# A change to a kernel

A Trainium2 kernel in raw Bass. Each change is traced through the code before it is run; then its result is given, and at the end why.

## The inputs

From the reference program:

~~~python
kernel_name = 'mk_metaformer_d4_conv_nchw512_r4_8f98a1'
~~~

The reference program's inputs, by name, type and shape:

~~~text
x: float32 [2, 128, 48, 48]
L0_conv_gn_w: float32 [128]
L0_conv_gn_b: float32 [128]
L0_conv_qkv_w: float32 [384, 128, 3, 3]
L0_conv_qkv_b: float32 [384]
L0_conv_scale: float32 [8]
L0_conv_out_w: float32 [128, 128, 3, 3]
L0_conv_out_b: float32 [128]
L0_ffn_gate_w: float32 [128, 8]
L0_ffn_w1: float32 [8, 128, 512]
L0_ffn_b1: float32 [8, 512]
L0_ffn_w2: float32 [8, 512, 128]
L0_ffn_b2: float32 [8, 128]
L0_ffn_ln_g: float32 [128]
L0_ffn_ln_b: float32 [128]
L1_conv_Wq: float32 [16, 128]
L1_conv_bq: float32 [16]
L1_conv_Wk: float32 [16, 128]
L1_conv_bk: float32 [16]
L1_conv_Wv: float32 [128, 128]
L1_conv_bv: float32 [128]
L1_ffn_Wr: float32 [128, 8]
L1_ffn_br: float32 [8]
L1_ffn_W1: float32 [8, 128, 512]
L1_ffn_b1: float32 [8, 512]
L1_ffn_W2: float32 [8, 512, 128]
L1_ffn_b2: float32 [8, 128]
L2_conv_conv_w: float32 [32, 128, 1, 1]
L2_conv_conv_b: float32 [32]
L2_conv_conv_k_w: float32 [1, 2, 1, 1]
L2_conv_conv_k_b: float32 [1]
L2_conv_conv_k2_w: float32 [1, 2, 1, 1]
L2_conv_conv_k2_b: float32 [1]
L2_conv_conv_kernel_w: float32 [25, 1, 1, 1]
L2_conv_conv_kernel_b: float32 [25]
L2_conv_conv_kernel2_w: float32 [9, 1, 1, 1]
L2_conv_conv_kernel2_b: float32 [9]
L2_conv_adap_bias: float32 [32]
L2_conv_atrous_bias: float32 [32]
L2_conv_fuse_w: float32 [128, 64, 1, 1]
L2_conv_fuse_b: float32 [128]
L2_ffn_weight: float32 [128, 128]
L2_ffn_bias: float32 [128]
L3_conv_dw_w: float32 [128, 1, 3, 3]
L3_conv_dw_b: float32 [128]
L3_conv_bn1_g: float32 [128]
L3_conv_bn1_b: float32 [128]
L3_conv_bn1_m: float32 [128]
L3_conv_bn1_v: float32 [128]
L3_conv_pw_w: float32 [128, 128, 1, 1]
L3_conv_pw_b: float32 [128]
L3_conv_bn2_g: float32 [128]
L3_conv_bn2_b: float32 [128]
L3_conv_bn2_m: float32 [128]
L3_conv_bn2_v: float32 [128]
L3_ffn_router_w: float32 [128, 8]
L3_ffn_w1: float32 [8, 128, 256]
L3_ffn_w2: float32 [8, 256, 128]
L3_ffn_w3: float32 [8, 128, 256]
~~~

## The kernel

This version passes the check below. Parts that the changes do not touch are left out, as marked.

~~~python
import math
import concourse.bass as bass
from concourse import mybir
from concourse.alu_op_type import AluOpType as ALU
from contextlib import ExitStack
F32 = mybir.dt.float32
F32R = mybir.dt.float32r
BF16 = mybir.dt.bfloat16
I32 = mybir.dt.int32
ACT = mybir.ActivationFunctionType
AX = mybir.AxisListType
ds = bass.ds
B, C, H, W = 2, 128, 48, 48
ROWS = B * H
TR = 8
T = TR * W
NT = ROWS // TR
# ... lines 18 to 20 left out
CH = T // 128
PW = W + 2
PF = W + 4
NH, DH = 8, 16
E = 8
QY, QX = 3, 8
WY, WX = QY + 6, QX + 6
KEYS = WY * WX
NQ = QY * QX
SPI = H // QY
NBLK = W // QX
HG = NH // 2
VA = HG * DH + 1
# ... lines 34 to 36 left out
PARTS = {1: 2, 2: 3}
JUDGED = C + E
TILES = {top: (top * (NTOK // PARTS[top]) + E * 127) // 128 for top in (1, 2)}
SLOTS = {top: -(-TILES[top] // GROUP) * GROUP for top in (1, 2)}
# ... lines 41 to 43 left out
    def __init__(self, engine, semaphore):
        self.engine, self.semaphore, self.count = engine, semaphore, 0
# ... lines 46 to 50 left out
    def __init__(self, columns):
        self.at, n = {}, 0
        for name, width in columns:
            self.at[name] = (n, width)
            n += width
        self.width = n
# ... lines 57 to 60 left out
    ("earlier", 128), ("tile_number", SLOTS[2]), ("order", E), ("lower", E * E),
# ... lines 62 to 74 left out
    def __init__(self, nc, name):
        self.nc, self.name, self.sems, self.ctx = nc, name, [], ExitStack()
    def sb(self, name, shape, dt=F32):
        return self.ctx.enter_context(self.nc.sbuf_tensor(f"{self.name}_{name}", shape, dt))
    def ps(self, name, shape=(128, 512), dt=F32):
        return self.ctx.enter_context(self.nc.psum_tensor(f"{self.name}_{name}", list(shape), dt))
# ... lines 81 to 91 left out
def rows48(ap):
    return ap.rearrange("p (r w) -> p r w", w=W)
# ... lines 94 to 99 left out
def layer_norm(nc, P, name, X, eps, out, loads=()):
    HELD = 4
# ... lines 102 to 106 left out
        normed = [s.sb(f"normed{u}", [128, CH, C]) for u in range(HELD)]
        turned = [s.ps(f"turned{u}") for u in range(2)]
# ... lines 109 to 189 left out
def group_norm(nc, P, XN, high, low, full, weights, weights_high, weights_low, weights_loaded, tables, tables_rounded, tables_loaded, clears, cleared):
    with Stage(nc, "gn") as s:
# ... lines 192 to 195 left out
        var, shifted, inv, rstd, gain, shift, drop = (
            s.sb(n, [128, B]) for n in ("var", "shifted", "inv", "rstd", "gain", "shift", "drop"))
# ... lines 198 to 203 left out
        with nc.Block() as block:
# ... lines 205 to 259 left out
            def _(act):
                act.wait_ge(weights_loaded, 32)
                act.activation(weights_high, weights, ACT.Copy).then_inc(weights_split, 1)
                act.wait_ge(inv_ready, 1)
                act.activation(rstd[:, :], inv[:, :], ACT.Sqrt).then_inc(rstd_ready, 1)
# ... lines 265 to 294 stand in the diff
        conv_ready, conv_used, skipped, step = map(s.sem, ("conv_ready", "conv_used", "skipped", "step"))
        squared, summed, inv_ready, factor_ready, scaled = (
            [s.sem(f"{n}{m}") for m in range(2)] for n in ("squared", "summed", "inv_ready", "factor_ready", "scaled"))
        prepared, weights_rounded, weights_split = map(s.sem, ("prepared", "weights_rounded", "weights_split"))
        zeroed = [s.sem(f"zeroed{k}") for k in range(QS)]
        queries_loaded = [s.sem(f"queries_loaded{k}") for k in range(QS)]
        parts_rounded, parts_split, keys_rounded, keys_split, values_staged = map(
            s.sem, ("parts_rounded", "parts_split", "keys_rounded", "keys_split", "values_staged"))
        scored, exped, v_turned, v_ready, mixed_ready, sums_inverted, own_ready, normed_ready, o_turned, o_stored, strip_rounded, strip_split = map(
            s.sem, ("scored", "exped", "v_turned", "v_ready", "mixed_ready", "sums_inverted", "own_ready", "normed_ready",
# ... lines 305 to 310 stand in the diff
        def rows_of(t):
            return slice(t * TR, (t + 1) * TR)
# ... lines 313 to 317 left out
        def windows(image, n):
            at = n % UPS * 2
            first, second = (min(max(bx * QX - 3, 0), W - WX) for bx in (at, at + 1))
# ... lines 321 to 332 left out
        with nc.Block() as block:
            @block.sync
            def _(sp):
                for k in range(STRIPS):
                    if k < QS:
                        sp.wait_ge(zeroed[k], 1)
                    else:
                        sp.wait_ge(scored, (k - QS + 1) * UPS)
                    sp.wait_ge(parts_split, k + 1)
# ... lines 342 to 347 stand in the diff
                    pool.tensor_tensor(X[:, rows_of(t), :], X[:, rows_of(t), :], V[:, rows_of(t), :], ALU.add).then_inc(skipped, 1)
                def split_queries(k):
                    pool.wait_ge(parts_rounded, k + 1)
                    pool.tensor_tensor(parts[k % 2][:, 1, :], strip_of(Q, k), parts[k % 2][:, 0, :], ALU.subtract).then_inc(parts_split, 1)
                def stage(n):
                    u = n % HELD
                    pool.wait_ge(keys_rounded, n + 1)
                    pool.tensor_tensor(held(keys[u][:, 1, :, :]), windows(K, n), held(keys[u][:, 0, :, :]), ALU.subtract).then_inc(keys_split, 1)
# ... lines 356 to 375 left out
                for n in range(HELD, UNITS):
                    stage(n)
                    k = n // UPS
                    if n % UPS == 0 and k <= 9:
                        pool.wait_ge(weights_rounded, 1)
                        pool.tensor_tensor(wout_low[:, k - 1, :], wout[:, k - 1, :], wout_high[:, k - 1, :], ALU.subtract).then_inc(weights_split, 1)
                    if n % UPS == 1 and k + 2 < STRIPS:
                        split_queries(k + 2)
                    if n % UPS == 1 and k >= 2:
# ... lines 385 to 390 stand in the diff
                    b, i = t // TB, t % TB
                    for k in range(first, last):
                        tap, w, x = into[k]
                        row = b * PW + i * TR + tap // 3
# ... lines 395 to 450 left out
                def convolve_out(t):
                    b, i = t // TB, t % TB
                    pe.wait_ge(strip_split, b * SPI + min(i * TR + TR, H - 1) // QY + 1)
                    if t >= 2:
                        pe.wait_ge(out_used, t - 1)
                    for k, (tap, w, x) in enumerate(out_of):
                        row = b * PW + i * TR + tap // 3
                        last = pe.matmul(rows48(scores[t % 2][:, 0:T]), w[:, tap, :], x[:, row:row + TR, tap % 3:tap % 3 + W],
                                         start=k == 0, stop=k == len(out_of) - 1)
                    last.then_inc(out_ready, 1)
# ... lines 461 to 468 left out
                for n in range(UNITS + 2):
# ... lines 470 to 472 left out
                    if 1 <= n <= UNITS:
                        weigh(n - 1)
                    if n >= 2:
# ... lines 476 to 483 stand in the diff
                def evacuate(t, c):
                    act.wait_ge(conv_ready, t * 3 + c + 1)
                    act.activation(images[c][:, rows_of(t), :], rows48(conv[c][:, 0:T]), ACT.Identity, bias=P("qkv_b", first=c, width=1)).then_inc(conv_used, 1)
                def root(m, t):
                    act.wait_ge(inv_ready[m], t + 1)
                    act.activation(squares[m][:, :, :], factor[m][:, :, :], ACT.Sqrt, scale=P("channel_scale")).then_inc(factor_ready[m], 1)
                def round_queries(k):
                    act.wait_ge(scaled[0], (k * QY + QY - 1) // TR + 1)
                    if k >= 2:
                        act.wait_ge(queries_loaded[(k - 2) % QS], ((k - 2) // QS + 1) * 16 * NH)
# ... lines 494 to 509 left out
                for n in range(UNITS):
# ... lines 511 to 514 left out
                    act.activation(probs[u][:, :, :, :].rearrange("k g p q -> k (g p q)"), scores[u][0:KEYS, 0:2 * NH * NQ], ACT.Exp).then_inc(exped, 1)
                    act.wait_ge(v_turned, n + 1)
                    act.activation(columns[u][:, :, :, 0:VA - 1].rearrange("k g p f -> k (g p) f"),
                                   turned_v[u][0:KEYS, 0:2 * C].rearrange("k (r f) -> k r f", f=VA - 1), ACT.Copy).then_inc(v_ready, 1)
                    if n == 0:
                        act.activation(wout_high, wout[:, :, :], ACT.Copy).then_inc(weights_rounded, 1)
                    if n % UPS == 0 and k + 2 < STRIPS:
                        round_queries(k + 2)
# ... lines 523 to 528 stand in the diff
                def square(m, t):
                    dve.wait_ge(conv_used, t * 3 + m + 1)
                    dve.tensor_tensor(squares[m][:, :, :], images[m][:, rows_of(t), :], images[m][:, rows_of(t), :], ALU.mult).then_inc(squared[m], 1)
                def invert(m, t):
                    dve.wait_ge(summed[m], t + 1)
                    link(dve.tensor_scalar(factor[m][:, :, :], rows48(lengths[m][:, 0:T]), 1e-6, None, ALU.add))
                    dve.reciprocal(factor[m][:, :, :], factor[m][:, :, :]).then_inc(inv_ready[m], 1)
# ... lines 536 to 577 left out
                for n in range(UNITS + 2):
                    if HELD <= n + 2 < UNITS:
                        round_keys(n + 2)
                    if 1 <= n <= UNITS:
# ... lines 582 to 590 stand in the diff
        for number, program in enumerate(programs):
            self.advance(number, program)
    def advance(self, number, program):
# ... lines 594 to 596 left out
    def run(self, until=math.inf):
        while self.due:
            entry = min(self.due, key=lambda entry: entry[0:2])
            if entry[0] >= until:
                return
            self.due.remove(entry)
            self.advance(*entry[1:])
    def alongside(self, program, until):
        for time in program:
            self.run(min(time, until))
        self.run(until)
class Engines:
    def __init__(self, **programs):
# ... lines 610 to 622 stand in the diff
    TP = NP // CH
    tiles = TILES[top]
    groups = SLOTS[top] // G
# ... lines 626 to 628 left out
    SENT = 1.3 * NP * top
    COST = 1.45 if gated_unit else 1.95
    led = lead.parts if lead else 0
    turned_banks = lead.banks if lead else 2
    norm_at = [lead.norm_at + TP * lead.gap * b for b in range(led)] + [(lead.end + 1.0 if lead else 0.0) + 26.0 * b for b in range(parts - led)]
# ... lines 634 to 639 stand in the diff
    MOVES = NP * top
    PACED = 2 * (parts - 1) * MOVES
    first_move = lead.sends_from if lead else 0
    def begun(move):
        return first_move + move * (parts * tiles - 5 - first_move) // PACED
    def fetched_at(b, i):
        if b == parts - 1:
            return expert_at[b] + tiles * COST + 6.0 + i * SENT / TP
        return max(expert_at[b + 1] + 6.0, expert_at[0] + begun((parts - 1 + b) * MOVES + i * MOVES // TP) * COST) + 2.0
    s = Stage(nc, name)
    both = range(parts)
    outputs = 2 if second else 1
    XIN, RING, HELD = 3, 4, 3
# ... lines 653 to 656 left out
    x_in, xg, own, gated, h, y, turned, x_turned, pre, out = ([] for _ in range(10))
    def allocate(b, sb):
        rows[b] = sb(f"{name}_rows{b}", [128, NP, JUDGED])
        if top == 2:
            others[b] = sb(f"{name}_others{b}", [128, NP, C])
        stats[b] = sb(f"{name}_stats{b}", [128, NP, 6])
        total[b], apart[b], squared[b], var[b], shifted[b], inv_var[b], best[b], behind[b], summed[b] = (
            sb(f"{name}_{n}{b}", [128, NP]) for n in ("total", "apart", "squared", "var", "shifted", "inv_var", "best", "behind", "summed"))
        rstd[b], scale[b], shift[b] = ([sb(f"{name}_{n}{m}{b}", [128, NP]) for m in range(outputs)] for n in ("rstd", "scale", "shift"))
        logits[b], below_peak[b], left[b], near[b], place[b] = (
            sb(f"{name}_{n}{b}", [128, NP, E]) for n in ("logits", "below_peak", "left", "near", "place"))
        pick[b] = [sb(f"{name}_pick{k}{b}", [128, NP, E]) for k in range(top)]
        peak[b], weight[b], slot[b] = ([sb(f"{name}_{n}{k}{b}", [128, NP]) for k in range(top)] for n in ("peak", "weight", "slot"))
        slot_at[b] = [sb(f"{name}_slot_at{k}{b}", [128, NP], I32) for k in range(top)]
        counted[b] = sb(f"{name}_counted{b}", [128, NP + 1, E], BF16)
        tiles_of[b], starts[b], ends[b] = (sb(f"{name}_{n}{b}", [128, E]) for n in ("tiles_of", "starts", "ends"))
        lower[b] = sb(f"{name}_lower{b}", [128, E, E])
        past[b] = sb(f"{name}_past{b}", [1, groups * G, E])
        passed[b] = sb(f"{name}_passed{b}", [1, groups * G])
        code[b] = sb(f"{name}_code{b}", [1, groups])
        codes[b] = sb(f"{name}_codes{b}", [1, groups], I32)
    def banks(for_turned, for_out):
        turned[:], out[:] = for_turned, for_out
    rows_turned, rows_copied, x_turned_ready, xg_ready, own_ready, pre_ready, gate_ready, h_ready, out_ready, y_ready, back_turned, added = map(
        s.sem, ("rows_turned", "rows_copied", "x_turned_ready", "xg_ready", "own_ready", "pre_ready", "gate_ready", "h_ready",
                "out_ready", "y_ready", "back_turned", "added"))
    measured, root_in, root_out, scale_ready, tokens_ready, kept_ready, picked, ranked, slots_ready, codes_ready, exp_in, exp_out, landed, mixing, step = (
# ... lines 684 to 689 left out
    fetched = [[s.sem(f"fetched{b}{i}") for i in range(TP)] for b in both]
    def per_token(ap):
# ... lines 692 to 699 stand in the diff
        return g // groups * tiles + min((g % groups + 1) * G, tiles)
    def expert_of(engine, b):
# ... lines 702 to 707 left out
        def expert(m):
            first = next(iter(held))
            return (held[first] >> (3 * (m - first * G))) & (E - 1)
        return load, expert
    def tensor_program(pe):
        def part(b):
            for t in range(TP):
                yield norm_at[b] + t * gap[b]
# ... lines 716 to 722 stand in the diff
                for j in range(CH):
                    last = pe.matmul(turned[n % 2][:, j * JUDGED:(j + 1) * JUDGED], chunk(X, n * CH + j), judge[:, :], start=True, stop=True)
                last.then_inc(rows_turned, 1)
# ... lines 726 to 731 stand in the diff
                                 start=False, stop=n == NP - 1)
            last.then_inc(ranked[b], 1)
            load, expert = expert_of(pe, b)
            for r in range(-2, tiles + 2):
                yield expert_at[b] + r * COST
                n = b * tiles + r
                if 0 <= r + 2 < tiles:
                    g, a = b * groups + (r + 2) // G, (r + 2) % G
                    if a == 0:
                        pe.wait_ge(x_loaded[g % XIN], g // XIN * 16 + 16)
                    if n >= 0:
# ... lines 743 to 748 stand in the diff
                        pe.wait_ge(h_ready, n - 2 + 1)
                    for c in range(4):
                        last = pe.matmul(pre[n % 2][:, c * 128:(c + 1) * 128], own[n % RING][:, c * 128:(c + 1) * 128], xg[n % RING][:, :],
# ... lines 752 to 1007 left out
    def gpsimd_program(pool):
# ... lines 1009 to 1015 left out
        def fetch(b, n, k):
            if n == 0 and k == 0:
                last = (b + 1) * groups
                pool.wait_ge(landed[b], 16 * NP * top)
# ... lines 1020 to 1023 left out
        def moves():
            yield sent_at
# ... lines 1026 to 1035 stand in the diff
                if i < PACED // 2:
                    send(1 + i // MOVES, n, k)
# ... lines 1038 to 1044 left out
    def sync_program(sp):
        def fetch(b):
            for i in range(groups):
                yield expert_at[b] + max((i - 2) * G, i * 0.1 - 2) * COST
                g = b * groups + i
                if i == 0:
                    sp.wait_ge(landed[b], 16 * NP * top)
                if g >= XIN:
                    sp.wait_ge(x_turned_ready, until(g - XIN))
                sp.dma_start(x_in[g % XIN][:, :, :], of_group(slots[b], i)).then_inc(x_loaded[g % XIN], 16)
        def store(b):
            for i in range(groups):
                yield expert_at[b] + (i + 1) * G * COST + 5
                g = b * groups + i
                sp.wait_ge(y_ready, until(g))
# ... lines 1060 to 1066 stand in the diff
                      gpsimd=gpsimd_program(nc.gpsimd), sync=sync_program(nc.sync))
    def finish():
        with s:
            for b in range(led, parts):
                allocate(b, lambda n, shape, dt=F32: s.ctx.enter_context(nc.sbuf_tensor(n, shape, dt)))
            x_in[:] = [s.sb(f"x_in{u}", [128, G, C]) for u in range(XIN)]
            xg[:] = [s.sb(f"xg{u}", [128, 128]) for u in range(RING)]
            own[:] = [s.sb(f"own{u}", [128, OWN]) for u in range(RING)]
            if gated_unit:
                gated[:] = [s.sb(f"gated{u}", [128, HID]) for u in range(HELD)]
            h[:] = [s.sb(f"h{u}", [128, HID]) for u in range(HELD)]
            y[:] = [s.sb(f"y{u}", [128, G, C]) for u in range(2)]
            turned[:], out[:], x_turned[:], pre[:] = ([s.ps(f"{n}{u}") for u in range(2)] for n in ("turned", "out", "x_turned", "pre"))
            with nc.Block() as block:
                @block.tensor
                def _(pe):
                    engines.tensor.run()
                @block.scalar
                def _(act):
                    engines.scalar.run()
                @block.vector
                def _(dve):
                    engines.vector.run()
                @block.gpsimd
                def _(pool):
                    engines.gpsimd.run()
                @block.sync
# ... lines 1094 to 1100 stand in the diff
    GS = B * GROUPS
    PIECES = 5
    PC = 512
    VC = C + 2
    STK = 112
    LOW_K, LOW_Q = 64, 96
    SCORES = 2
    RING = 6
    with Stage(nc, "at") as s:
        q, k = (s.sb(n, [STK, NTOK], F32R) for n in ("q", "k"))
        high = [s.sb(f"high{m}", [128, T], F32R) for m in range(2)]
# ... lines 1112 to 1149 left out
        staged = [s.sb(f"staged{u}", [STK, T], F32R) for u in range(2)]
        peaks = s.sb("peaks", [128, CH, PIECES])
# ... lines 1152 to 1154 left out
        probs = [s.sb(f"probs{r}", [128, T]) for r in range(RING)]
        inv = s.sb("inv", [128, CH])
        normed = s.sb("normed", [128, CH, C])
        sampled = [s.ps(f"sampled{u}") for u in range(2)]
        scores = [s.ps(f"scores{u}") for u in range(SCORES)]
        mixed = [s.ps(f"mixed{c}") for c in range(CH)]
        turned = s.ps("turned")
        q_staged, sampled_ready, sampled_used, peaks_ready, peaks_turned, peaks_staged, scored, exped, mixed_ready, normed_ready, mix_turned, added, step = map(
# ... lines 1163 to 1194 stand in the diff
                    pe.wait_ge(added, g + 1)
                    for c in range(CH):
                        last = pe.matmul(turned[0:32, c * 128:(c + 1) * 128], peak_parts[:, c, :], P("identity"), start=True, stop=True)
                    last.then_inc(peaks_turned, 1)
                def weigh(g, b, n):
                    pe.wait_ge(exped, g * KC + n + 1 + SCORES)
# ... lines 1201 to 1206 left out
                def turn_mix(g):
                    pe.wait_ge(normed_ready, g + 1 + 1)
                    for c in range(CH):
                        last = pe.transpose(turned[:, c * 128:(c + 1) * 128], normed[:, c, :], P("identity"))
                    last.then_inc(mix_turned, 1)
# ... lines 1212 to 1224 stand in the diff
                    weigh(g, b, KC - 1)
                    if after is not None:
                        turn_peaks(g + 1)
                pe.sem_inc(scored, SCORES)
                pe.sem_inc(mixed_ready, RING)
# ... lines 1230 to 1236 stand in the diff
                act.preload_act_table(ACT.Exp)
# ... lines 1238 to 1255 stand in the diff
                    dve.tensor_reduce(minus_peak[:, :], peaks[:, :, :], AX.X, ALU.max, negate=True).then_inc(peak_step, 1)
                    dve.wait_ge(peak_step, g * 2 + 1)
# ... lines 1258 to 1262 left out
                    dve.tensor_copy(staged[u][0:32, :], turned[0:32, 0:T]).then_inc(peaks_staged, 1)
# ... lines 1264 to 1273 left out
                def add(g):
                    dve.wait_ge(mix_turned, g + 1 + 1)
# ... lines 1276 to 1289 stand in the diff
                dve.sem_inc(mix_turned, 1)
                dve.sem_inc(normed_ready, 1)
# ... lines 1292 to 1300 stand in the diff
    TAPS = 10
    CM = 32
# ... lines 1303 to 1499 left out
        shifted, inv, root, gain, shift = (s.sb(n, [128, 2]) for n in ("shifted", "inv", "root", "gain", "shift"))
# ... lines 1501 to 1505 left out
        image = lambda tensor, b: tensor[:, b * H:(b + 1) * H, :]
# ... lines 1507 to 1584 left out
def build(nc, x, params, masks, query_side, wqkv_in, wout_in, w1_0, w2_0, b2_0, w1_1, w2_1, b2_1, w13_3, w2_3, out):
    IN, OUT, BESIDE = E * (512 + 4), E * 512, E * C
    slots, results = ([nc.dram_tensor(f"{n}{b}", (SLOTS[2] * 128, C), F32, kind="Internal").ap() for b in range(max(PARTS.values()))] for n in ("slots", "results"))
    with ExitStack() as ctx:
        sb = lambda name, shape, dt=F32: ctx.enter_context(nc.sbuf_tensor(name, shape, dt))
        X = sb("X", [128, ROWS, W])
        U = sb("U", [128, ROWS, W])
        params_sb = sb("params_sb", [128, PARAMS.width])
        judge = {layer: sb(f"judge_{layer}", [128, JUDGED]) for layer in (0, 1, 3)}
        router_bias = sb("router_bias", [128, E])
        zeros = sb("zeros", [128, C])
        earlier, ones = (sb(n, [128, 128], BF16) for n in ("earlier", "ones"))
        loaded, conv_loaded, masks_loaded, loaded_0, loaded_1, loaded_3, slots_cleared = map(
            nc.alloc_semaphore, ("loaded", "conv_loaded", "masks_loaded", "loaded_0", "loaded_1", "loaded_3", "slots_cleared"))
        def P(name, rows=128, first=0, width=None):
            at, w = PARAMS[name]
            return params_sb[0:rows, at + first:at + first + (width or w - first)]
        def images(tensor):
            return tensor[:, :, :].rearrange("p (b r) w -> p b (r w)", b=B)
        with Stage(nc, "given") as s:
            parts = s.sb("parts", [128, 4, E])
            sums = s.ps("sums")
            params_loaded, parts_ready, summed = map(s.sem, ("params_loaded", "parts_ready", "summed"))
            with nc.Block() as block:
# ... lines 1609 to 1618 left out
                def _(dve):
# ... lines 1620 to 1624 left out
                    dve.tensor_scalar(parts[:, 3, :], P("gate_0"), P("ln_b"), None, ALU.mult).then_inc(parts_ready, 1)
                    for layer in (0, 1, 3):
                        dve.tensor_copy(judge[layer][:, 0:C], P("identity"))
                    dve.tensor_copy(earlier[:, :], P("earlier"))
                    dve.tensor_copy(ones[:, :], P("ones"))
                    dve.wait_ge(parts_ready, 1)
                    dve.wait_ge(summed, 1)
# ... lines 1632 to 1637 stand in the diff
            wout = lsb("wout", [128, 9, C])
            masks_sb = lsb("masks_sb", [128, 9, KEYS], F32R)
            query_side_sb = lsb("query_side_sb", [128, NH, NQ], F32R)
            high, low, wqkv_high, wqkv_low = (lsb(name, shape, F32R) for name, shape in (
                ("high", [128, B * PW, PW]), ("low", [128, B * PW, PW]), ("wqkv_high", [128, 9, 3 * C]), ("wqkv_low", [128, 9, 3 * C])))
            with ExitStack() as given:
                wqkv, masks_in, side_in, full = (given.enter_context(nc.sbuf_tensor(name, shape, F32, side="right")) for name, shape in (
                    ("wqkv", [128, 27 * C]), ("masks_in", [1 + QY + QX, 9, KEYS]), ("side_in", [1 + QY + QX, NH, NQ]), ("full", [128, ROWS, W])))
                layer_norm(nc, P, "ln0", X, 1e-6, U, loads=[(wqkv[:, :], wqkv_in, conv_loaded), (flat(wout), wout_in, conv_loaded),
                                                            (masks_in[:, :, :], masks, masks_loaded), (side_in[:, :, :], query_side, masks_loaded)])
                group_norm(nc, P, U, high, low, full, wqkv[:, :], flat(wqkv_high), flat(wqkv_low), conv_loaded,
# ... lines 1649 to 1669 stand in the diff
        quantised(nc, P, U, X)
# ... lines 1671 to 1677 stand in the diff
                @block.sync
                def _(sp):
                    sp.dma_start(out.rearrange("b c h w -> c b (h w)"), images(X)).then_inc(stored, 16)
                    sp.wait_ge(stored, 16)
def _pack(given):
    import numpy as np
    f = np.float32
    groups = lambda n: np.kron(np.eye(128 // n, dtype=f), np.ones((n, n), f))
# ... lines 1686 to 1718 left out
    values = {
        "identity": np.eye(128, dtype=f), "ones": np.ones((128, 128), f),
        "group_mean": groups(8) / 8, "same_head": groups(DH),
        "own_head": np.concatenate([np.kron(np.eye(HG, dtype=f), np.ones((NQ, 1), f)), np.zeros((128 - HG * NQ, HG), f)]),
        "channel_scale": np.repeat(column(g["L0_conv_scale"]), DH, axis=0),
        "earlier": np.triu(np.ones((128, 128), f), 1),
# ... lines 1725 to 1749 left out
    for name, (at, width) in PARAMS.at.items():
# ... lines 1751 to 1756 left out
        for v, first in enumerate((0, block, length - block)):
# ... lines 1758 to 1763 left out
    rows, columns = outside(H, QY, WY), outside(W, QX, WX)
    keys = np.zeros((1 + QY + QX, 3, 3, WY, WX), np.float32)
    keys[0] = 1
    keys[1:1 + QY] = rows.transpose(1, 0, 2)[:, :, None, :, None]
    keys[1 + QY:] = columns.transpose(1, 0, 2)[:, None, :, None, :]
    queries = np.zeros((1 + QY + QX, NH, QY, QX), np.float32)
# ... lines 1770 to 1788 left out
    masks, query_side = _window_masks()
# ... lines 1790 to 1807 left out
~~~

## The check

Each version is built for the chip and then run in the instruction-level simulator with its race detector on. The run must end, and the outputs must be finite and agree with the reference within bounds. A version can fail by a data race, a semaphore race, a deadlock, NaN or inf, wrong values, a read of memory that it has not written, or a refusal by the build. The simulator fills memory that was never written with NaN and refuses most reads of bytes that still belong to an earlier tile. The race detector takes semaphore waits and drains, with what follows from them, as order. Queue order serves between TensorE's matmuls and transposes, except in the row-tile case below; on another engine it does not order a compute instruction's write after an earlier compute instruction's read, whatever the distance. It also counts as data races, when nothing orders them, two engines on one PSUM bank and 32-partition quadrant, reads included; two matmuls from different row tiles of one tiling mode into one bank and quadrant; and two Pool instructions in which different Q7 cores both read or both write the same 16 partitions, the cores being counted from each operand's start partition. A wait on an engine's compute instruction covers its earlier compute instructions. Most reads of SBUF or PSUM bytes last written under another tensor's name are refused, padding included.

## Change 1, to the kernel above

~~~diff
--- before.py
+++ after.py
@@ -265,30 +265,34 @@
                 act.wait_ge(affine_ready, 1)
                 act.activation(full[:, H:2 * H, :], XN[:, H:2 * H, :], ACT.Identity, bias=shift[:, 1:2], scale=gain[:, 1:2])
                 act.activation(inside(high, 1), XN[:, H:2 * H, :], ACT.Identity, bias=shift[:, 1:2], scale=gain[:, 1:2]).then_inc(second_ready, 1)
-def attention_layer(nc, P, high, low, wqkv_high, wqkv_low, wout, masks, query_side, V, Q, K, X):
+def attention_layer(nc, P, high, low, wqkv_high, wqkv_low, wout, masks, query_side, V, Q, K, X, release, follow):
     STRIPS = B * SPI
     UPS = NBLK // 2
     UNITS = STRIPS * UPS
     HELD = 3
     QS = 3
     with Stage(nc, "l0") as s:
-        with ExitStack() as released:
-            squares = [released.enter_context(nc.sbuf_tensor(f"l0_squares{m}", [128, TR, W], F32)) for m in range(2)]
-            factor = [released.enter_context(nc.sbuf_tensor(f"l0_factor{m}", [128, TR, W], F32)) for m in range(2)]
-        queries = [s.sb(f"queries{k}", [128, NH, 2, QY * W], F32R) for k in reversed(range(QS))][::-1]
-        parts = [s.sb(f"parts{k}", [128, 2, QY * W], F32R) for k in range(2)]
-        keys = [s.sb(f"keys{u}", [128, 2, 2, KEYS], F32R) for u in range(HELD)]
-        values = [s.sb(f"values{u}", [128, 2, KEYS]) for u in range(HELD)]
-        probs = [s.sb(f"probs{u}", [KEYS, 2, 2, HG * NQ]) for u in range(2)]
-        columns = [s.sb(f"columns{u}", [KEYS, 2, 2, VA]) for u in range(2)]
-        inv = [s.sb(f"inv{u}", [HG * NQ, 4]) for u in range(2)]
-        own = [s.sb(f"own{u}", [HG * NQ, 4, HG]) for u in range(2)]
-        normed = [s.sb(f"normed{u}", [HG * NQ, 2, C]) for u in range(2)]
         strip = [s.sb(f"strip{k}", [128, QY, W]) for k in range(2)]
-        scores = [s.ps(f"scores{u}") for u in range(2)]
-        turned_v = [s.ps(f"turned_v{u}") for u in range(2)]
+        with ExitStack() as early:
+            def of_early(n, shape, dt=F32):
+                return early.enter_context(nc.sbuf_tensor(f"l0_{n}", shape, dt, side="right"))
+            with ExitStack() as released:
+                squares = [released.enter_context(nc.sbuf_tensor(f"l0_squares{m}", [128, TR, W], F32, side="right")) for m in range(2)]
+                factor = [released.enter_context(nc.sbuf_tensor(f"l0_factor{m}", [128, TR, W], F32, side="right")) for m in range(2)]
+            queries = [of_early(f"queries{k}", [128, NH, 2, QY * W], F32R) for k in reversed(range(QS))][::-1]
+            parts = [of_early(f"parts{k}", [128, 2, QY * W], F32R) for k in range(2)]
+            keys = [of_early(f"keys{u}", [128, 2, 2, KEYS], F32R) for u in range(HELD)]
+            values = [of_early(f"values{u}", [128, 2, KEYS]) for u in range(HELD)]
+            probs = [of_early(f"probs{u}", [KEYS, 2, 2, HG * NQ]) for u in range(2)]
+            columns = [of_early(f"columns{u}", [KEYS, 2, 2, VA]) for u in range(2)]
+            inv = [of_early(f"inv{u}", [HG * NQ, 4]) for u in range(2)]
+            own = [of_early(f"own{u}", [HG * NQ, 4, HG]) for u in range(2)]
+            normed = [of_early(f"normed{u}", [HG * NQ, 2, C]) for u in range(2)]
+        release()
         mixed = [s.ps(f"mixed{u}") for u in range(2)]
         turned_o = [s.ps(f"turned_o{u}") for u in range(2)]
+        turned_v = [s.ps(f"turned_v{u}") for u in range(2)]
+        scores = [s.ps(f"scores{u}") for u in range(2)]
         conv = [mixed[0], mixed[1], turned_o[0]]
         lengths = [turned_o[1], turned_v[1]]
         wout_high, wout_low = wqkv_high[:, :, 0:C], wqkv_low[:, :, 0:C]
@@ -305,6 +309,11 @@
                     "o_turned", "o_stored", "strip_rounded", "strip_split"))
         out_ready, out_used = map(s.sem, ("out_ready", "out_used"))
         images = (Q, K, V)
+        END = 70.0
+        def x_ready(engine, n):
+            engine.wait_ge(out_used, n + 1)
+        following, loads = follow(Lead(2, 11.6, 5.8, 2, END, 0, 1.3, fold_at=27.0), x_ready)
+        following.banks(mixed, turned_o)
         taps = lambda w_high, w_low: [(tap, w, x) for tap in range(9) for w, x in ((w_high, high), (w_high, low), (w_low, high))]
         into, out_of = taps(wqkv_high, wqkv_low), taps(wout_high, wout_low)
         HALF = 14
@@ -342,6 +351,10 @@
                     for h in range(NH):
                         part = slice(h * DH, (h + 1) * DH)
                         sp.dma_start(queries[k % QS][part, h, :, :].bitcast(F32), parts[k % 2][part, :, :].bitcast(F32)).then_inc(queries_loaded[k % QS], 16)
+                sp.wait_ge(o_turned, UNITS)
+                for target, source, arrived in loads:
+                    sp.dma_start(target, source).then_inc(arrived, 16)
+                following.engines.sync.run(END)
             @block.gpsimd
             def _(pool):
                 def add_skip(t):
@@ -385,6 +398,7 @@
                         split_strip(k - 2)
                 for k in range(STRIPS - 2, STRIPS):
                     split_strip(k)
+                following.engines.gpsimd.run(END)
             @block.tensor
             def _(pe):
                 def convolve(t, c, first, last):
@@ -476,8 +490,11 @@
                         turn(n - 2)
                 pe.wait_ge(exped, UNITS)
                 pe.wait_ge(weights_split, 9)
-                for t in range(NT):
-                    convolve_out(t)
+                def convolutions():
+                    for t in range(NT):
+                        yield 5.8 * t
+                        convolve_out(t)
+                following.engines.tensor.alongside(convolutions(), END)
             @block.scalar
             def _(act):
                 act.preload_act_table(ACT.Sqrt)
@@ -523,6 +540,8 @@
                     if n % UPS == 2 and k >= 1:
                         round_strip(k - 1)
                 round_strip(STRIPS - 1)
+                act.preload_act_table(ACT.Sqrt)
+                following.engines.scalar.run(END)
             @block.vector
             def _(dve):
                 link = Chain(dve, step)
@@ -582,9 +601,12 @@
                         normalise(n - 1)
                     if n >= 2:
                         gather(n - 2)
-                for t in range(NT):
-                    dve.wait_ge(out_ready, t + 1)
-                    dve.scalar_tensor_tensor(X[:, rows_of(t), :], rows48(scores[t % 2][:, 0:T]), P("out_b"), X[:, rows_of(t), :], ALU.add, ALU.add).then_inc(out_used, 1)
+                def additions():
+                    for t in range(NT):
+                        yield 5.8 * t + 5.8
+                        dve.wait_ge(out_ready, t + 1)
+                        dve.scalar_tensor_tensor(X[:, rows_of(t), :], rows48(scores[t % 2][:, 0:T]), P("out_b"), X[:, rows_of(t), :], ALU.add, ALU.add).then_inc(out_used, 1)
+                following.engines.vector.alongside(additions(), END)
 class Programs:
     def __init__(self, *programs):
         self.due = []
@@ -610,13 +632,14 @@
         self.tensor, self.scalar, self.vector, self.gpsimd, self.sync = (
             programs[n] for n in ("tensor", "scalar", "vector", "gpsimd", "sync"))
 class Lead:
-    def __init__(self, parts, norm_at, gap, banks, end, sends_from, fold_at=None):
-        self.parts, self.norm_at, self.gap, self.banks, self.end, self.sends_from, self.fold_at = parts, norm_at, gap, banks, end, sends_from, fold_at
+    def __init__(self, parts, norm_at, gap, banks, end, sends_from, send_gap, fold_at=None):
+        self.parts, self.norm_at, self.gap, self.banks, self.end = parts, norm_at, gap, banks, end
+        self.sends_from, self.send_gap, self.fold_at = sends_from, send_gap, fold_at
 class Mixture:
     def __init__(self, allocate, banks, engines, finish):
         self.allocate, self.banks, self.engines, self.finish = allocate, banks, engines, finish
 def mixture(nc, P, name, X, room, eps, judge, bias, top, renormalise, w_in, w_out, b2, act_func, weights_loaded, loads, slots, slots_cleared, results,
-            earlier, ones, second=None, gated_unit=False, lead=None, x_ready=None):
+            earlier, ones, second=None, gated_unit=False, lead=None, x_ready=None, send_paced=None):
     G = GROUP
     parts = PARTS[top]
     NP = NC // parts
@@ -634,6 +657,7 @@
     gap = [lead.gap] * led + [1.0] * (parts - led) if lead else [1.0] * parts
     judged_at = [norm_at[b] + TP * gap[b] for b in range(parts)]
     sent_at = judged_at[0] + 11.0
+    send_gap = lead.send_gap if lead else 1.3
     expert_at = [(lead.end + 5.0 if lead else 26.0 + SENT) + tiles * COST * b for b in range(parts)]
     weights_at = [judged_at[b] + (8.5 if lead else 16.0) for b in range(parts)]
     fold_at = lead.fold_at if lead else expert_at[0] - 12
@@ -692,8 +716,10 @@
         return along(ap, E)
     def every(ap, n):
         return ap.rearrange("p (a e) -> p a e", a=1).broadcast_to([ap.shape[0], n, ap.shape[1]])
+    def apart_placed(b):
+        return b < led and turned_banks == 2
     def placed(b):
-        return turned[0][:, 0:(NP + 1) * E]
+        return (out[1] if apart_placed(b) else turned[0])[:, 0:(NP + 1) * E]
     def of_group(tensor, i):
         return tensor[i * G * 128:(i + 1) * G * 128, :].rearrange("(a p) c -> p a c", p=128)
     def until(g):
@@ -716,7 +742,7 @@
                 n = b * TP + t
                 if b < led:
                     x_ready(pe, n)
-                if b > 0 and t == 0:
+                if b > 0 and t == 0 and not apart_placed(b):
                     pe.wait_ge(slots_ready[b - 1], top)
                 if n >= turned_banks:
                     pe.wait_ge(rows_copied, n - turned_banks + 1)
@@ -726,6 +752,8 @@
             yield judged_at[b] + 8.0
             pe.wait_ge(rows_copied, (b + 1) * TP)
             pe.wait_ge(picked[b], 1)
+            if b > 0 and apart_placed(b):
+                pe.wait_ge(slots_ready[b - 1], top)
             pe.matmul(placed(b), earlier[:, :], counted[b][:, :, :].rearrange("p n e -> p (n e)"), start=True, stop=False)
             for n in range(NP):
                 last = pe.matmul(placed(b)[:, (n + 1) * E:].rearrange("p (n e) -> p n e", e=E), ones[:, :], every(counted[b][:, n, :], NP - n),
@@ -743,6 +771,8 @@
                         pe.wait_ge(xg_ready, n + 1)
                     pe.transpose(x_turned[n % 2][:, 0:128], x_in[g % XIN][:, a, :], P("identity")).then_inc(x_turned_ready, 1)
                 if 0 <= r < tiles:
+                    if n == 0 and led:
+                        pe.wait_ge(slots_ready[led - 1], top)
                     pe.wait_ge(xg_ready, n + 1)
                     pe.wait_ge(own_ready, n + 1)
                     if n >= 2:
@@ -1026,10 +1056,12 @@
             pool.wait_ge(*slots_cleared)
             for n in range(NP):
                 for k in range(top):
-                    yield sent_at + 1.3 * (n * top + k)
+                    yield sent_at + send_gap * (n * top + k)
+                    if send_paced:
+                        send_paced(pool, n * top + k)
                     send(0, n, k)
             for i in range(PACED):
-                yield max(sent_at + SENT, expert_at[0] + begun(i) * COST)
+                yield max(sent_at + send_gap * MOVES, expert_at[0] + begun(i) * COST)
                 if begun(i) > 0:
                     pool.wait_ge(pre_ready, begun(i))
                 n, k = i % MOVES // top, i % top
@@ -1060,7 +1092,8 @@
                 sp.dma_start(of_group(results[b], i), y[g % 2][:, :, :]).then_inc(stored[g % 2], 16)
         def load():
             yield lead.end if lead else 0.0
-            for target, source, arrived in loads:
+            for n, (target, source, arrived) in enumerate(loads):
+                yield lead.end + 16.0 * n + 20.0 if lead else 0.0
                 sp.dma_start(target, source).then_inc(arrived, 16)
         return Programs(load(), *[program(b) for b in both for program in (fetch, store)])
     engines = Engines(tensor=tensor_program(nc.tensor), scalar=scalar_program(nc.scalar), vector=vector_program(nc.vector),
@@ -1094,7 +1127,7 @@
                 def _(sp):
                     engines.sync.run()
     return Mixture(allocate, banks, engines, finish)
-def attention(nc, P, XN, X):
+def attention(nc, P, XN, X, follow):
     KEYS = H * W
     KC = KEYS // 128
     GROUPS = KEYS // T
@@ -1163,32 +1196,46 @@
             s.sem, ("q_staged", "sampled_ready", "sampled_used", "peaks_ready", "peaks_turned", "peaks_staged", "scored", "exped",
                     "mixed_ready", "normed_ready", "mix_turned", "added", "step"))
         peak_step, inv_ready = s.sem("peak_step"), s.sem("inv_ready")
+        PERIOD, STEP = 25.0, 1.33
+        END = PERIOD * GS
+        def planned(g, n):
+            return PERIOD * g + STEP * n if isinstance(g, int) else 0.0
         def groups(engine, body):
-            for b in range(B):
-                body(b * GROUPS, 0, b, b)
-                with engine.Fori(0, GROUPS // 2 - 1) as i:
-                    for u in range(2):
-                        body(i * 2 + (b * GROUPS + 1 + u), 1 - u, b, b)
-                body(b * GROUPS + GROUPS - 1, 1, b, b + 1 if b + 1 < B else None)
+            yield from body(0, 0, 0, 0)
+            with engine.Fori(0, GROUPS // 2 - 1) as i:
+                for u in range(2):
+                    yield from body(i * 2 + (1 + u), 1 - u, 0, 0)
+            yield from body(GROUPS - 1, 1, 0, 1)
+            for g in range(GROUPS, GS):
+                yield from body(g, g % 2, 1, 1 if g + 1 < GS else None)
+        def bank_of(u, piece, alone):
+            return sampled[1 if alone else (u + piece) % 2]
+        def x_ready(engine, n):
+            engine.wait_ge(added, n + 1 + 2)
+        def send_paced(engine, move):
+            engine.wait_ge(scored, (GROUPS + 2) * KC + 2 * move - 2)
+        following = follow(Lead(1, PERIOD * GROUPS + 12, 4.0, 1, END, 14, 2 * STEP), x_ready, send_paced)
+        following.banks([sampled[0], sampled[0]], [])
         with nc.Block() as block:
             @block.gpsimd
             def _(pool):
                 pool.tensor_copy(staged[0][:, :], q[:, 0:T]).then_inc(q_staged, 1)
                 def stage(g, u, b, after):
+                    yield planned(g, -0.5)
                     if after is not None:
                         pool.wait_ge(scored, g * KC + SCORES)
                         pool.tensor_copy(staged[1 - u][:, :], q[:, ds((g + 1) * T, T)]).then_inc(q_staged, 1)
-                groups(pool, stage)
+                following.engines.gpsimd.alongside(groups(pool, stage), END)
             @block.tensor
             def _(pe):
-                def sample(g, u, image, j, c):
+                def sample(g, u, image, j, c, alone=False):
                     piece = c * PIECES + j
                     number = g * (CH * PIECES) + piece
                     if piece == 0:
                         pe.wait_ge(q_staged, g + 1)
-                    pe.wait_ge(sampled_used, number + 1)
+                    pe.wait_ge(sampled_used, number + (2 if alone else 1))
                     cols = min(PC, KEYS - j * PC)
-                    pe.matmul(sampled[(u + piece) % 2][:, 0:cols], staged[u][:, c * 128:(c + 1) * 128],
+                    pe.matmul(bank_of(u, piece, alone)[:, 0:cols], staged[u][:, c * 128:(c + 1) * 128],
                               k[:, image * KEYS + j * PC:image * KEYS + j * PC + cols], start=True, stop=True).then_inc(sampled_ready, 1)
                 def turn_peaks(g):
                     pe.wait_ge(peaks_ready, g + 1)
@@ -1212,13 +1259,14 @@
                 def body(g, u, b, after):
                     pe.wait_ge(peaks_staged, g + 1)
                     for n in range(KC):
+                        yield planned(g, n)
                         pe.wait_ge(exped, g * KC + n + 1)
                         pe.matmul(scores[n % SCORES][:, 0:T], k[:, (b * KC + n) * 128:(b * KC + n + 1) * 128], staged[u][:, :],
                                   start=True, stop=True).then_inc(scored, 1)
                         if n >= 2:
                             weigh(g, b, n - 2)
                         if after is not None and n < CH * PIECES:
-                            sample(g + 1, 1 - u, after, n % PIECES, n // PIECES)
+                            sample(g + 1, 1 - u, after, n % PIECES, n // PIECES, alone=b == 1)
                         if n == 5 and not (isinstance(g, int) and g == 0):
                             turn_mix(g - 1)
                     weigh(g, b, KC - 2)
@@ -1230,7 +1278,7 @@
                 for piece in range(CH * PIECES):
                     sample(0, 0, 0, piece % PIECES, piece // PIECES)
                 turn_peaks(0)
-                groups(pe, body)
+                following.engines.tensor.alongside(groups(pe, body), END)
                 turn_mix(GS - 1)
             @block.scalar
             def _(act):
@@ -1238,18 +1286,20 @@
                 act.sem_inc(exped, SCORES)
                 def body(g, u, b, after):
                     for n in range(KC):
+                        yield planned(g, n)
                         act.wait_ge(scored, g * KC + n + 1 + SCORES)
                         act.wait_ge(mixed_ready, g * KC + n + 1)
                         act.activation(probs[n % RING][:, :], scores[n % SCORES][:, 0:T], ACT.Exp).then_inc(exped, 1)
-                groups(act, body)
+                following.engines.scalar.alongside(groups(act, body), END)
             @block.vector
             def _(dve):
                 link = Chain(dve, step)
-                def take_peaks(g, u, pieces):
+                def take_peaks(g, u, pieces, alone=False):
                     for piece in pieces:
+                        yield planned(g, piece - KC)
                         c, j = piece // PIECES, piece % PIECES
                         dve.wait_ge(sampled_ready, g * (CH * PIECES) + piece + 1)
-                        dve.tensor_reduce(peaks[:, c, j:j + 1], sampled[(u + piece) % 2][:, 0:min(PC, KEYS - j * PC)], AX.X, ALU.max).then_inc(sampled_used, 1)
+                        dve.tensor_reduce(peaks[:, c, j:j + 1], bank_of(u, piece, alone)[:, 0:min(PC, KEYS - j * PC)], AX.X, ALU.max).then_inc(sampled_used, 1)
                 def stage_peaks(g, u):
                     dve.wait_ge(sampled_used, (g + 1) * (CH * PIECES) + FREE)
                     dve.wait_ge(peaks_turned, g + 1)
@@ -1276,14 +1326,16 @@
                     dve.scalar_tensor_tensor(tile(X, g), rows48(turned[:, 0:T]), P("bv"), tile(X, g), ALU.add, ALU.add).then_inc(added, 1)
                 def body(g, u, b, after):
                     before = not (isinstance(g, int) and g == 0)
+                    yield planned(g, 0)
                     if before:
                         normalise(g - 1)
                     if after is not None:
-                        take_peaks(g + 1, 1 - u, range(6))
+                        yield from take_peaks(g + 1, 1 - u, range(6), alone=b == 1)
                     if before:
                         add(g - 1)
                     if after is not None:
-                        take_peaks(g + 1, 1 - u, range(6, CH * PIECES))
+                        yield from take_peaks(g + 1, 1 - u, range(6, CH * PIECES), alone=b == 1)
+                        yield planned(g, KC - 3)
                         stage_peaks(g + 1, 1 - u)
                 dve.sem_inc(sampled_used, FREE)
                 dve.sem_inc(peaks_turned, 1)
@@ -1292,9 +1344,10 @@
                 dve.sem_inc(added, 2)
                 link(dve.memset(peak_parts[:, :, :], 0.0))
                 dve.wait_ge(q_staged, 1)
-                take_peaks(0, 0, range(CH * PIECES))
+                for _ in take_peaks(0, 0, range(CH * PIECES)):
+                    pass
                 stage_peaks(0, 0)
-                groups(dve, body)
+                following.engines.vector.alongside(groups(dve, body), END)
                 normalise(GS - 1)
                 add(GS - 1)
 def dynamic_conv(nc, P, XN, X):
@@ -1632,6 +1685,7 @@
                     dve.tensor_copy(router_bias[:, :], sums[:, 3 * E:4 * E])
                     for k, layer in enumerate((0, 1, 3)):
                         dve.scalar_tensor_tensor(judge[layer][:, C:JUDGED], sums[:, k * E:(k + 1) * E], -1.0 / C, parts[:, k, :], ALU.mult, ALU.add)
+        cleared = (slots_cleared, 16 * max(PARTS.values()))
         with ExitStack() as layer:
             lsb = lambda name, shape, dt=F32, side="left": layer.enter_context(nc.sbuf_tensor(name, shape, dt, side=side))
             flat = lambda w: w[:, :, :].rearrange("p a b -> p (a b)")
@@ -1649,21 +1703,38 @@
                            (masks_in, side_in), (masks_sb, query_side_sb), masks_loaded,
                            [(slots[b].rearrange("(a p) c -> p a c", p=128), zeros[:, :].rearrange("p (a c) -> p a c", a=1).broadcast_to([128, SLOTS[2], C]))
                             for b in range(max(PARTS.values()))], slots_cleared)
-            Q, K = (lsb(n, [128, ROWS, W], F32, side="right") for n in ("Q", "K"))
-            attention_layer(nc, P, high, low, wqkv_high, wqkv_low, wout, masks_sb, query_side_sb, U, Q, K, X)
-        in_a, out_a, beside_a = sb("in_a", [128, IN]), sb("out_a", [128, OUT]), sb("beside_a", [128, BESIDE])
+            convolved = layer.enter_context(ExitStack())
+            Q, K = (convolved.enter_context(nc.sbuf_tensor(n, [128, ROWS, W], F32, side="right")) for n in ("Q", "K"))
+            in_a = out_a = beside_a = first = None
+            weights_a, first_lead, loads_b = ctx.enter_context(ExitStack()), ctx.enter_context(ExitStack()), []
+            def experts_1(lead, x_ready):
+                nonlocal in_a, out_a, beside_a, first
+                in_a, out_a, beside_a = (weights_a.enter_context(nc.sbuf_tensor(n, [128, width], F32, side="right")) for n, width in (
+                    ("in_a", IN), ("out_a", OUT), ("beside_a", BESIDE)))
+                first = mixture(nc, P, "m1", X, U, 1e-5, judge[0], router_bias[:, :], 2, False, in_a[:, :], out_a, beside_a, ACT.Gelu, (loaded_0, 48),
+                                loads_b, slots, cleared, results, earlier, ones, second=1e-5, lead=lead, x_ready=x_ready)
+                for b in range(lead.parts):
+                    first.allocate(b, lambda n, shape, dt=F32: first_lead.enter_context(nc.sbuf_tensor(n, shape, dt, side="right")))
+                return first, [(in_a[:, :], w1_0, loaded_0), (out_a[:, :], w2_0, loaded_0), (beside_a[:, :], b2_0, loaded_0)]
+            attention_layer(nc, P, high, low, wqkv_high, wqkv_low, wout, masks_sb, query_side_sb, U, Q, K, X, convolved.close, experts_1)
         with ExitStack() as until_3:
             in_b, out_b, beside_b = (until_3.enter_context(nc.sbuf_tensor(n, [128, width], F32)) for n, width in (
                 ("in_b", IN), ("out_b", OUT), ("beside_b", BESIDE)))
-            mixture(nc, P, "m1", X, U, 1e-5, judge[0], router_bias[:, :], 2, False, in_a[:, :], out_a, beside_a, ACT.Gelu, (loaded_0, 48),
-                    [(in_a[:, :], w1_0, loaded_0), (out_a[:, :], w2_0, loaded_0), (beside_a[:, :], b2_0, loaded_0),
-                     (in_b[:, :], w1_1, loaded_1), (out_b[:, :], w2_1, loaded_1), (beside_b[:, :], b2_1, loaded_1)],
-                    slots, (slots_cleared, 16 * max(PARTS.values())), results, earlier, ones, second=1e-5).finish()
+            loads_b.extend([(in_b[:, :], w1_1, loaded_1), (out_b[:, :], w2_1, loaded_1), (beside_b[:, :], b2_1, loaded_1)])
+            first.finish()
+            first_lead.close()
             layer_norm(nc, P, "ln2", X, 1e-6, U)
-            attention(nc, P, U, X)
-            mixture(nc, P, "m3", X, U, 1e-5, judge[1], P("br"), 1, False, in_b[:, :], out_b, beside_b, ACT.Gelu, (loaded_1, 48),
-                    [(in_a[:, 0:OUT], w13_3, loaded_3), (out_a[:, 0:OUT // 2], w2_3, loaded_3)],
-                    slots, (slots_cleared, 16 * max(PARTS.values())), results, earlier, ones).finish()
+            third = None
+            def experts_3(lead, x_ready, send_paced):
+                nonlocal third
+                third = mixture(nc, P, "m3", X, U, 1e-5, judge[1], P("br"), 1, False, in_b[:, :], out_b, beside_b, ACT.Gelu, (loaded_1, 48),
+                                [(in_a[:, 0:OUT], w13_3, loaded_3), (out_a[:, 0:OUT // 2], w2_3, loaded_3)],
+                                slots, cleared, results, earlier, ones, lead=lead, x_ready=x_ready, send_paced=send_paced)
+                for b in range(lead.parts):
+                    third.allocate(b, lambda n, shape, dt=F32: until_3.enter_context(nc.sbuf_tensor(n, shape, dt, side="right")))
+                return third
+            attention(nc, P, U, X, experts_3)
+            third.finish()
         layer_norm(nc, P, "ln4", X, 1e-6, U)
         dynamic_conv(nc, P, U, X)
         layer_norm(nc, P, "ln5", X, 1e-5, U)
@@ -1671,7 +1742,7 @@
         layer_norm(nc, P, "ln6", X, 1e-6, U)
         pruned(nc, P, U, X)
         mixture(nc, P, "m7", X, U, 1e-5, judge[3], None, 2, True, in_a[:, 0:OUT], out_a, None, ACT.Silu, (loaded_3, 32), [],
-                slots, (slots_cleared, 16 * max(PARTS.values())), results, earlier, ones, gated_unit=True).finish()
+                slots, cleared, results, earlier, ones, gated_unit=True).finish()
         with Stage(nc, "store") as s:
             stored = s.sem("stored")
             with nc.Block() as block:
~~~

### Trace

1. The hunks, in the diff's order.
- `attention_layer`: early tensors move to the right side, `strip` goes first, `release()` frees Q and K, and the PSUM order becomes mixed, turned_o, turned_v, scores.
- A `Lead` of 2 parts with END 70; `following.banks(mixed, turned_o)`.
- sync waits `o_turned` and loads in_a, out_a and beside_a; the m1 programs run beside the output convolution.
- `Lead` gains `send_gap`; `mixture` gains `send_paced`, `apart_placed` and moved `slots_ready` waits; loads are spaced.
- `attention`: schedule yields, `alone` sampling in bank 1, and m3's first part run in `sampled[0]`.
- `build`: in_a, out_a, beside_a and the lead tensors go on the right; `first`, `third` and `cleared` are new names.

2. Do in_a, out_a and beside_a overwrite live Q and K? IN is 8·516 = 4128 floats (16512 B), OUT 16384 B, BESIDE 4096 B: 36992 B. Q and K hold 2·18432 = 36864 B, so the weights cover Q, K and 128 B of `queries2`. Sync first executes `sp.wait_ge(o_turned, UNITS)`. The last turn on TensorE follows the last scores, the values transpose and the mix, whose waits take in the reads of Q and K and the split keys. The writes come after all of these. Closed by that wait.

3. The lead's per-part tensors lie on queries, parts, keys and values. With NP = 12 a part takes 6528 B of rows, 6144 B of others and a few KiB more. Could an engine write there while TensorE still reads? VectorE starts the lead after `gather(UNITS - 1)`; ScalarE after `round_strip(STRIPS - 1)`; Pool after `split_strip(STRIPS - 1)`, which feeds on the strips. All follow the last `o_turned` through the `o_stored`/`strip_rounded` chain, as far as the printed names show; the bodies are left out. `strip`, still needed by those engines, is now on the left, outside the reused bytes.

4. squares and factor (6144 B) formerly shared bytes only with `queries2` (9216 B), the first allocated of the reversed list. On the right side the same order is kept, so among the early tensors the overlap is again with `queries2` only, and `zeroed[k]` still serves.

5. PSUM in l0: `turned` is mixed and `out` is turned_o. The first lead transpose at 11.6 waits `out_used` 1, which VectorE increments after its attention reads of mixed and turned_o. conv_out writes scores, other banks. n = 2 waits `rows_copied` 1. `placed(0)` and `placed(1)` share turned_o[1], 13·8 = 104 columns; the second ranking waits `slots_ready[0]` to reach 2. No collision.

6. Schedule in l0: convolution t sits at 5.8t, addition t at 5.8t + 5.8, norm n at 11.6 + 5.8n. Norm 0 on TensorE comes after convolution 2 is issued (11.6 is not below 11.6 in `run`). Convolution 2 needs `out_used` 1, from addition 0. The last, t = 11, is at 63.8 and its addition at 69.6, below 70. Ranking of part 1 is at 34.8 + 23.2 + 8 = 66. No cycle among the printed lines.

7. Does a PSUM read cross END, under the name `m1_out1`, of bytes written as `l0_turned_o1`? Part 1 is judged at 58 and ranked at 66; `sent_at` plans slots 11 after judging, so about 69, under 70. The reading VectorE lines are left out, so this stays a risk and not a finding.

8. Programs that begin before `finish()` with empty `xg` and `own` would fail. expert_at[0] = 75 and COST is 1.95, so r = -2 is at 71.1 on TensorE and the sync fetch at 71.1; in attention END = 300 gives 301.1. Both lie past END. `load` first yields `lead.end`, and `entry[0] >= until` stops it, so `loads_b` is filled by `extend` before it is iterated.

9. Attention sampling: the two-bank wait is `number + 1`, which with two free credits means piece number - 2 is read. With one bank the piece before must be read: `number + 2`. First alone piece is group 7, number 105, waiting for 107, which is 105 reads plus FREE. Group 6 is sampled in the body of group 5 with b = 0, and VectorE uses the same `alone=b == 1`. Both sides agree on the bank.

10. Does m3 write `sampled[0]` while group 6's peaks are unread? The lead starts at 25·6 + 12 = 162, inside body 6, after `pe.wait_ge(peaks_staged, g + 1)`. stage_peaks follows all 15 reads. Closed by that wait. `turned` holds the same bank twice; n ≥ 1 waits `rows_copied` n. 3·136 = 408 columns and 19·8 = 152 fit.

11. `added` starts at 2, so `n + 3` means tile n is added. Tile 5 is turned at 162 + 20 = 182; add(5) is issued after the first six peaks, about 158. The loop groups: i = 0, 1 and u = 0, 1 give 1..4, then 5, then 6..11 with u = g % 2; staged alternates correctly. In the loop `planned` gives 0.0, so no lead entry is emitted into the loop body.

12. Pool: move k waits scored 144 + 2k + 16 - 18 + … is better computed directly: (6 + 2)·18 + 2k - 2 = 142 + 2k. Move 17 waits 176, below 218 in all. stage(9) at 224.67 follows move 10, which needs 162; stage itself needs 164. Moves do not wait on work that needs a later stage. m3's paced sends: begun ends at 14 + 35·31//36 = 44, below 50 tiles.

13. Could m3 use fold_at None? `fold_at = lead.fold_at if lead else ...` gives None; the user of it is left out. m3 passes no `second`, so its use there is not shown. The write target of `room` U in the lead is left out too.

14. Space: m1's total is the earlier set split between two sides. In attention one part with NP = 18 is added, roughly 17 KiB; the attention tensors are partly left out and the total cannot be formed.

15. Weighing: no printed line is unordered, and semaphore counts agree. The riskiest new access is the DMA of weights over Q and K, closed by `sp.wait_ge(o_turned, UNITS)`; next is sampled[0], closed by `peaks_staged`. What remains is unseen: attention's space, fold_at and reads across END. The forecast is a pass.

Verdict before the run: it passes the check (chance of passing: 64 in 100).

### Result

The version deadlocked.

~~~text
DeadlockException: Deadlock detected!
simulate(): machine quiescent with 5 timeline(s) still parked — deadlock:
  Core 0: PL waits for PE, PE waits for SP, SP waits for PL.
  The program has branches, so an instruction said to be still to come may never run.
  Core 0: PL is stuck at I-24915 (RegisterMove, just before kernel.py:1044): m3_pre_ready (Sem174) is 24 and must be >= 25. PE I-21598 (Matmult, kernel.py:781) would add 1, but comes 6 instructions after I-21590, where PE is stuck; 25 more instructions would add to it.
  Core 0: PE is stuck at I-21590 (EventSemaphore, just before kernel.py:772): m3_x_loaded1 (Sem216) is 32 and must be >= 48. SP I-25094 (DMACopy, kernel.py:1086) would add 16, but comes 1 instruction after I-25093, where SP is stuck; 2 more instructions would add to it.
  Core 0: SP is stuck at I-25093 (EventSemaphore, just before kernel.py:1086): m3_landed1 (Sem206) is 208 and must be >= 288. PL I-24916 (DMACopy, kernel.py:1044) would add 16, but comes 1 instruction after I-24915, where PL is stuck; 4 more instructions would add to it.
  Core 0: DVE is stuck at I-24121 (EventSemaphore, just after kernel.py:998): m3_out_ready (Sem177) is 22 and must be >= 23. PE I-21632 (Matmult, kernel.py:793) would add 1, but comes 17 instructions after I-21590, where PE is stuck; 27 more instructions would add to it.
  ... the rest is left out
~~~

## Trying a fix

Pool holds at `m3_pre_ready` 25 (it is 24), PE at `m3_x_loaded1` 48 (32), SP at `m3_landed1` 288 (208); the rest is cut. In m3 `tiles` is 25 and `PACED` is 36. `Lead(1, ..., END, 14, ...)` makes `begun(i)` 14 + i·31//36. The count 208 is 13 moves; the fourteenth, i = 13, needs 14 + 11 = 25, and the last send of part 1, i = 17, needs 28. But PE, after 24 tiles, waits for part 1's first group, which SP fetches only after all 18 sends. So the argument 14 closes the cycle. Step 12 checked only the final move. A repair must keep `begun(17)` at 23 or less; a start of 0 gives 17·45//36 = 21, the old pace. m1 already starts at 0: its last sends need 21 and 43 of 31 and 62 tiles.

~~~diff
--- before.py
+++ after.py
@@ -1215,5 +1215,5 @@
         def send_paced(engine, move):
             engine.wait_ge(scored, (GROUPS + 2) * KC + 2 * move - 2)
-        following = follow(Lead(1, PERIOD * GROUPS + 12, 4.0, 1, END, 14, 2 * STEP), x_ready, send_paced)
+        following = follow(Lead(1, PERIOD * GROUPS + 12, 4.0, 1, END, 0, 2 * STEP), x_ready, send_paced)
         following.banks([sampled[0], sampled[0]], [])
         with nc.Block() as block:
~~~

The last send of part 1 now needs 21 tiles, which PE finishes before it waits for part 1, so `landed[1]` reaches 288. The paced moves begin at 305, still past END at 300. Pool now meets part 1's first send earlier and likely waits there for its slots; it already met it before the ranking at 344. No count or space total changes. A race or stale read that the deadlock hid remains the main risk. Chance of passing: 82 in 100.

The patched version passed the check.

The run confirms that the deadlock is gone and that nothing behind it fails the check; the patched version was not run on a chip. It cures the fault, giving up the change's later start for part 1's sends. "must keep `begun(17)` at 23 or less" is too tight: the message shows `m3_pre_ready` at 24, so 24 serves. "Step 12 checked only the final move" holds for `begun` alone. "No count" changes is false: the `pre_ready` thresholds do. That Pool waits for slots is a guess, since the body of `send` is left out. "it already met it before the ranking at 344" is false: part 1 is judged at 301 + 6 = 307 and ranked at 315, and under change 1 its first send stood at 305 + 14·1.95 = 332.3, after the ranking. Only the patch, at 305, puts it before. m1 needs no mending.

## Why change 1 failed

The rule is the code's: sends that a part's fetch waits for must not wait on a tile that TensorE issues after its own wait for that fetch. Here that is tile 24, the last of part 0, as well as all of part 1's tiles. Before the change m3 had no lead, and `first_move` 0 kept the rule. A chip would hang too; the Trainium skill's page on debugging hangs names unsatisfiable semaphore waits as a cause.

The trace in hindsight. Step 12 went wrong: "begun ends at 14 + 35·31//36 = 44, below 50 tiles". It tested the last move against all tiles and assumed that every tile could run without the paced sends. Step 1 does not list the `Lead` value 14. The printed `sp.wait_ge(landed[b], 16 * NP * top)` in `fetch`, with `send(1 + i // MOVES, n, k)` for the first half, shows that move 17 must be released by part 0's tiles. Even 25 tiles would not have met its threshold, and the prefetch `0 <= r + 2 < tiles` tightens the limit to 24.

Step 12 also puts stage(9) at 224.67; 225 - 0.5·1.33 is about 224.3, which changes nothing. Step 6's "No cycle among the printed lines" covered only l0, and step 15 carried "semaphore counts agree" over to m3 unverified.

To carry over. When a change moves the thresholds of a paced producer, by its starting offset or otherwise, compare its threshold at the last item of each batch, not at the last item overall, with the progress the consumer can make before that batch arrives, prefetch waits included.
